# A change to a kernel

A Trainium2 kernel in raw Bass. Each change is traced through the code before it is run; then its result is given, and at the end why.

## The inputs

From the reference program:

~~~python
kernel_name = 'mk_xattn_ffn_d1_seqx_r4_6466b8'
~~~

The reference program's inputs, by name, type and shape:

~~~text
x: float32 [16, 128, 512]
ctx_2048: float32 [16, 128, 512]
L0_xattn_Wq: float32 [512, 512]
L0_xattn_Wk: float32 [128, 512]
L0_xattn_Wv: float32 [128, 512]
L0_xattn_Wfc: float32 [512, 512]
L0_xattn_bfc: float32 [512]
L0_ffn_w_gating: float32 [2, 512, 2048]
L0_ffn_w_linear: float32 [2048, 512]
~~~

## The kernel

This version passes the check below. Parts that the changes do not touch are left out, as marked.

~~~python
from contextlib import ExitStack
import concourse.bass as bass
from concourse import mybir
F32 = mybir.dt.float32
F32R = mybir.dt.float32r
F16 = mybir.dt.float16
BF16 = mybir.dt.bfloat16
FP8 = mybir.dt.float8e4
ALU = mybir.AluOpType
ACT = mybir.ActivationFunctionType
AX_X = mybir.AxisListType.X
AX_XY = mybir.AxisListType.XY
P = 128
D = 512
KT = D // P
BATCHES = 16
SEQ = 128
NB = 4
TOK = NB * SEQ
BLOCKS = BATCHES // NB
HEADS, GROUPS, HD = 32, 8, 16
HPG = HEADS // GROUPS
PAIRS = GROUPS // 2
HIDDEN = 2048
HT = HIDDEN // P
EPS = 1e-5
FP8_MAX = 240.0
NEG, ONE, QUARTER = -1.0, 1.0, HD ** -0.5
TILES = NB * GROUPS
LAG = 3
PBUF = LAG + 1
VPARTS = 3
VW = VPARTS * HD + 1
UHEADS = 2 * HPG
USES = HEADS // UHEADS
CHUNK = 1024
MAX_ROWS = 4
SROWS = 96
W_KV, W_Q, W_FC, W_GATE, W_LIN = 0, 1, 3, 5, 5 + HT
CHUNKS = W_LIN + HT // 2
LIN_PIECES_FIRST = [(0, 5), (5, 9), (9, 11), (11, 12), (12, 13), (13, 14), (14, 16), (0, 0)]
LIN_PIECES = [(0, 0), (0, 2), (2, 4), (4, 6), (6, 9), (9, 12), (12, 16), (0, 0)]
W_PLACES = 6
W_PLACES_LATE = (0, 1, 4)
W_SLOTS = 15
W_LAG = 4
W_BEFORE_MOVES = [(W_PLACES, 9), (9, 12), (12, W_SLOTS)]
W_AT_QUERY = [(5, 7), (7, 8), (8, 9), (9, 12)]
SLOTS = TILES + LAG + 1
K_MOVES = PAIRS * 3
Q_MOVES = 3
SCORE_ORDER = {
    True: [b_s for pair in range(PAIRS - 1) for b_s in ((0, 2 * pair), (0, 2 * pair + 1), (1, 2 * pair))]
    + [(0, GROUPS - 2), (0, GROUPS - 1), (1, GROUPS - 2)] + [(1, s) for s in range(1, GROUPS, 2)]
    + [(b, s) for b in range(2, NB) for s in range(GROUPS)],
    False: [(b, s) for b in range(NB) for s in range(GROUPS)],
}
BESIDE = {
    True: {0: 2, 1: 1, 2: 2, 3: 1, 4: 2, 5: 1, 6: 2, 7: 1, 8: 2, 9: 2, 10: 2},
    False: {4: 2, 5: 2, 6: 2, 7: 2, 8: 0, 9: 0, 10: 2, 11: 2, 12: 2, 13: 2, 14: 2, 15: 2},
}
IN_SLOT = {
    True: {n: 1 for n in (0, 2, 3, 4, 6, 7, 8, 9, 10, 11, 12, 13, 14, 15)},
    False: {n: 1 for n in (2, 3, 4, 6, 7, 8, 9, 10, 11, 12, 13, 14)},
}
MAX_BESIDE = {True: 7, False: 9}
NEGATED_IN_SLOT = {True: {7: 2, 16: 3}, False: {7: 2, 15: 3}}
MAX_IN_SLOT = {True: {2: 1, 9: 2, 17: 3}, False: {2: 1, 9: 2, 17: 3}}
def score_table(first):
    order, n, beside, in_slot, before = SCORE_ORDER[first], 0, {}, {}, {}
# ... lines 71 to 76 left out
    for slot in range(TILES):
        if slot in MAX_IN_SLOT[first]:
            before[MAX_IN_SLOT[first][slot]] = n
        k = IN_SLOT[first].get(slot, 0)
        in_slot[slot] = order[n:n + k]
        n += k
    assert n == TILES
    return beside, in_slot, before
SCORES = {first: score_table(first) for first in (True, False)}
LAST_STEPS = ([(u, 0, 2) for u in range(3)] + [(u, 0, 3) for u in range(3, 7)]
              + [(u, 2, NB) for u in range(3)] + [(u, 3, NB) for u in range(3, 7)]
              + [(u, 0, NB) for u in range(7, HT)])
LAST_TURN_OUT, LAST_X2, LAST_PROJECT_OUT, LAST_RESIDUAL, LAST_NORM2, LAST_X2_2 = 1, 2, 2, 3, 5, 6
LAST_LIN = [(0, HT - 3), (HT - 3, HT)]
TURN_OUT, OUT_PARTS = 13, 14
PROJECT_OUT = {16: (0, 1), 17: (1, 2), 18: (2, 3), 19: (3, 4)}
RESIDUAL, NORM2, TURN_X2 = 20, 22, 24
DOWN_OUT, FINISH = 7, 8
CONTEXT_IN_SLOT = {17: 0, 18: 1, 19: 2, 23: 3}
STATS_IN_SLOT = {21: 0, 25: 1, 26: 2, 27: 3}
K_SLOT = TILES
def xattn_ffn_kernel(nc, x_d, ctx_d, w_d, bfc_d, out_d):
    ctx = ExitStack()
    with ctx:
        def sb(name, shape, dt):
            return ctx.enter_context(nc.sbuf_tensor(name, shape, dt))
        def shared(first, second):
            with ExitStack() as inner:
                a = [inner.enter_context(nc.sbuf_tensor(*s)) for s in first]
            b = [ctx.enter_context(nc.sbuf_tensor(*s)) for s in second]
            return a + b
        def sem(name):
            return ctx.enter_context(nc.semaphore(name))
        wk = sb("wk", [P, 2, KT, P], F32R)
        wv = sb("wv", [P, KT, 2, P], F32R)
        wq = sb("wq", [P, 2, KT, D], F32R)
        wfc = sb("wfc", [P, 2, KT, D], F32R)
        wgate8 = sb("wgate8", [P, HT, KT, 2, P], FP8)
        wlin8 = sb("wlin8", [P, HT, D], FP8)
        bias = sb("bias", [P, D], F32)
        ident = sb("ident", [P, P], F32)
        max_sel = sb("max_sel", [P, 2, P], F32)
        half_neg = sb("half_neg", [P, NB], F32)
        stage, act8 = shared([("stage", [P, 2, CHUNK], F32)], [("act8", [P, HT, TOK], FP8)])
        stage2 = sb("stage2", [P, CHUNK], F32)
        xin = sb("xin", [P, NB, D], F32)
        x1 = sb("x1", [P, NB, D], F32)
        xn2 = sb("xn2", [P, D], F32)
        cin, khl = shared([("cin", [P, KT, TOK], F32)], [("khl", [P, 2, 2, TOK], F32R)])
        cq = sb("cq", [P, 2, KT, TOK], F32R)
        xT, p32, phi, plo = shared(
            [("xT", [P, 2, KT, TOK], F32R)],
# ... lines 129 to 141 left out
        orec = sb("orec", [P, 2, UHEADS], F32)
        ao = sb("ao", [P, D], F32)
        stage3, aoT = shared([("stage3", [P, CHUNK], F32)], [("aoT", [P, 2, KT, P], F32R)])
        x2T = sb("x2T", [P, KT, TOK], FP8)
# ... lines 146 to 154 left out
        bank = [ctx.enter_context(nc.psum_tensor(f"bank{i}", [P, D], F32)) for i in range(8)]
        A, T, O, G = bank[0:2], bank[2:4], bank[4:6], bank[6:8]
# ... lines 157 to 161 left out
        x_in = [sem(f"x_in{b}") for b in range(NB)]
        x1_in = [sem(f"x1_in{b}") for b in range(NB)]
        c_in = sem("c_in")
        w_in = [sem(f"w_in{i}") for i in range(W_PLACES)]
        b_in = sem("b_in")
        k_stacked = sem("k_stacked")
        q_stacked = [sem(f"q_stacked{p}") for p in range(PAIRS)]
        m_stacked = [sem(f"m_stacked{i}") for i in range(2)]
        stored = [sem(f"stored{b}") for b in range(NB)]
        parity_ok = sem("parity_ok")
        filled = sem("filled")
        consts = sem("consts")
        w_hi = sem("w_hi")
        w_used = sem("w_used")
        sel_in = sem("sel_in")
        c_hi, c_lo = sem("c_hi"), sem("c_lo")
        stat1, mv1_ok, var1_ok, rstd1_ok, xn_ok = (
            sem("stat1"), sem("mv1_ok"), sem("var1_ok"), sem("rstd1_ok"), sem("xn_ok"))
        xT_done, xT_hi, xT_lo = sem("xT_done"), sem("xT_hi"), sem("xT_lo")
        k_done, k_hi, k_lo = sem("k_done"), sem("k_hi"), sem("k_lo")
        v_done, v_half, v_sum, v_hi, v_rest, v_mid, v_ok = (
            sem("v_done"), sem("v_half"), sem("v_sum"), sem("v_hi"), sem("v_rest"), sem("v_mid"), sem("v_ok"))
        q_done, q_hi, q_lo = sem("q_done"), sem("q_hi"), sem("q_lo")
        xb_ok = sem("xb_ok")
        s_done, max_ok, mhi_ok, mneg_ok, mT_done, mrow_ok = (
            sem("s_done"), sem("max_ok"), sem("mhi_ok"), sem("mneg_ok"), sem("mT_done"), sem("mrow_ok"))
        st_done, p32_ok, phi_ok, plo_ok = sem("st_done"), sem("p32_ok"), sem("phi_ok"), sem("plo_ok")
        pv_done, osum_ok, orec_ok, ao_ok = sem("pv_done"), sem("osum_ok"), sem("orec_ok"), sem("ao_ok")
        aoT_done, aoT_hi, aoT_lo, fc_done = sem("aoT_done"), sem("aoT_hi"), sem("aoT_lo"), sem("fc_done")
        x1_ok, stat2, mv2_ok, var2_ok, rstd2_ok, xn2_ok, x2T_done, x2T_ok = (
            sem("x1_ok"), sem("stat2"), sem("mv2_ok"), sem("var2_ok"), sem("rstd2_ok"), sem("xn2_ok"),
            sem("x2T_done"), sem("x2T_ok"))
        gate_done, ff_done, gate_ok, ff_ok, gelu_ok, prod_ok, act_ok = (
            sem("gate_done"), sem("ff_done"), sem("gate_ok"), sem("ff_ok"), sem("gelu_ok"), sem("prod_ok"),
            sem("act_ok"))
        lin_done, y_ok, out_ok = sem("lin_done"), sem("y_ok"), sem("out_ok")
        def tok(b):
            return slice(b * SEQ, (b + 1) * SEQ)
        def place_of(c):
            return c % W_PLACES if c < W_SLOTS else W_PLACES_LATE[c % len(W_PLACES_LATE)]
        def slot_chunk(n):
            c = W_SLOTS + n // 2
            return c if n >= 0 and n % 2 == 0 and c < CHUNKS else None
        def chunk_place(c):
            p = place_of(c)
            if p < 2:
                return stage[:, p, :]
            if p < 4:
                return x1[:, 2 * p - 4:2 * p - 2, :].rearrange("p b n -> p (b n)")
            return stage2[:, :] if p == 4 else stage3[:, :]
        def chunk_in(c):
            return w_in[place_of(c)], 16 * sum(place_of(e) == place_of(c) for e in range(c + 1))
        def is_first(t):
            return isinstance(t, int) and t == 0
        def position(t, i, s):
            return SCORE_ORDER[is_first(t)].index((i, s))
        block = ctx.enter_context(nc.Block())
        @block.sync
        def _(sp):
            def load_chunk(c):
                before = [e for e in range(c) if place_of(e) == place_of(c)]
                if before:
                    sp.wait_ge(w_used, before[-1] + 1)
                sp.dma_start(chunk_place(c), w_d[c]).then_inc(chunk_in(c)[0], 16)
            def stack_k(t):
                sp.wait_ge(k_lo, 2 * (t + 1))
                for pair in range(PAIRS):
                    for slot, part in enumerate((0, 0, 1)):
                        sp.dma_start(ks[32 * slot:32 * slot + 32, pair, :, :].bitcast(F32),
                                     khl[32 * pair:32 * pair + 32, part, :, :].bitcast(F32)).then_inc(k_stacked, 16)
            def stack_q(t):
                sp.wait_ge(q_lo, HPG * (t + 1))
                for pair in range(PAIRS):
                    for slot, part in enumerate((0, 1, 0)):
                        sp.dma_start(qs[32 * slot:32 * slot + 32, pair, :, :].bitcast(F32),
                                     cq[32 * pair:32 * pair + 32, part, :, :].bitcast(F32)).then_inc(q_stacked[pair], 16)
            def stack_max(t, i):
                sp.wait_ge(mrow_ok, NB * t + i + 1)
                n = PAIRS * HPG
                for r in range(MAX_ROWS):
                    sp.dma_start(qs[SROWS + r:SROWS + r + 1, :, :, tok(i)].rearrange("o a j k -> o (a j) k").bitcast(F32),
                                 mrow[r * n:(r + 1) * n, i % 2, :].bitcast(F32)).then_inc(m_stacked[i % 2], 16)
            def store(f, i):
                sp.wait_ge(out_ok, NB * f + i + 1)
                sp.dma_start(out_d[f, i], x1[:, i, :]).then_inc(stored[i], 16)
            def next_input(t, i):
                sp.wait_ge(xn_ok, NB * t + i + 1)
                sp.dma_start(xin[:, i, :], x_d[t + 1, i]).then_inc(x_in[i], 16)
            def residual_input(t, i):
                if not is_first(t):
                    sp.wait_ge(stored[i], 16 * t)
                elif i == 0:
                    sp.wait_ge(w_used, W_SLOTS)
                sp.dma_start(x1[:, i, :], x_d[t, i]).then_inc(x1_in[i], 16)
            def moves(t, last):
                first = is_first(t)
                for stage_n, stack in enumerate((stack_k, stack_q, lambda t: stack_max(t, 0))):
                    if first:
                        for c in range(*W_BEFORE_MOVES[stage_n]):
                            load_chunk(c)
                    stack(t)
                if not last:
                    sp.wait_ge(k_stacked, 16 * K_MOVES * (t + 1))
                    sp.dma_start(cin[:, :, :], ctx_d[t + 1]).then_inc(c_in, 16)
                    for b in range(NB):
                        next_input(t, b)
                for n in range(SLOTS):
                    i, g = divmod(n, GROUPS)
                    if first and slot_chunk(n):
                        load_chunk(slot_chunk(n))
                    if n - 1 in MAX_IN_SLOT[first]:
                        stack_max(t, MAX_IN_SLOT[first][n - 1])
                    if g == 0 and i and not first:
                        store(t - 1, i - 1)
                    if g == 2 and 1 <= i < NB:
                        residual_input(t, i - 1)
                residual_input(t, NB - 1)
            for b in range(NB):
                sp.dma_start(xin[:, b, :], x_d[0, b]).then_inc(x_in[b], 16)
            load_chunk(W_KV)
            sp.dma_start(cin[:, :, :], ctx_d[0]).then_inc(c_in, 16)
            for c in range(W_KV + 1, W_PLACES):
                load_chunk(c)
            sp.dma_start(bias[:, :], bfc_d.partition_broadcast(P)).then_inc(b_in, 16)
            moves(0, False)
            with sp.Fori(1, BLOCKS - 1) as t:
                moves(t, False)
            moves(BLOCKS - 1, True)
            for i in range(NB):
                store(BLOCKS - 1, i)
            for i in range(NB):
                sp.wait_ge(stored[i], 16 * BLOCKS)
        @block.tensor
        def _(pe):
            def three(out, a, b, first, last):
                pe.matmul(out, a[1], b[0], start=first, stop=False)
                pe.matmul(out, a[0], b[1], start=False, stop=False)
                return pe.matmul(out, a[0], b[0], start=False, stop=last)
            def project_k(t):
                if is_first(t):
                    pe.wait_ge(w_used, W_KV + 1)
                else:
                    pe.wait_ge(mrow_ok, NB * t)
                for k in range(KT):
                    pe.wait_ge(c_lo, KT * t + k + 1)
                    mm = three(k_bank[:, :], [wk[:, p, k, :] for p in range(2)], [cq[:, p, k, :] for p in range(2)],
                               k == 0, k == KT - 1)
                mm.then_inc(k_done, 1)
            def project_v(t):
                if not is_first(t):
                    pe.wait_ge(orec_ok, NB * USES * t)
                for b in range(NB):
                    out = O[b // 2][:, 2 * P * (b % 2):2 * P * (b % 2) + 2 * P]
                    for k in range(KT):
                        for part in (1, 0):
                            mm = pe.matmul(out, cq[:, part, k, tok(b)], wv[:, k, :, :].rearrange("p a n -> p (a n)"),
                                           start=k == 0 and part == 1, stop=k == KT - 1 and part == 0)
                    if b % 2:
                        mm.then_inc(v_done, 1)
# ... lines 321 to 334 left out
            def project_q(t, j):
                if j == 0:
                    pe.wait_ge(xT_lo, NB * t + NB)
                    pe.wait_ge(k_lo, 2 * (t + 1))
                    if is_first(t):
                        pe.wait_ge(w_used, W_Q + 2)
                if j >= 2:
                    pe.wait_ge(q_lo, HPG * t + j - 1)
                for k in range(KT):
                    mm = three(A[j % 2][:, :], [wq[:, p, k, j * P:(j + 1) * P] for p in range(2)],
                               [xT[:, p, k, :] for p in range(2)], k == 0, k == KT - 1)
                mm.then_inc(q_done, 1)
# ... lines 347 to 362 left out
            def turn_max(t, i):
                pe.wait_ge(mneg_ok, NB * t + i + 1)
                pe.wait_ge(max_ok, TILES * t + SCORES[is_first(t)][2][i])
                pe.transpose(A[0][:, 0:P], mneg[:, :].bitcast(F32), ident[:, :]).then_inc(mT_done, 1)
            def scores_t(t, n):
                i, g = divmod(n, GROUPS)
                if g == 0:
                    pe.wait_ge(m_stacked[i % 2], 16 * MAX_ROWS * (NB // 2 * t + i // 2 + 1))
                    if is_first(t) and i == 0:
                        pe.wait_ge(sel_in, 1)
                if n >= 2:
                    pe.wait_ge(phi_ok, TILES * t + n - 1)
                pe.matmul(T[n % 2][:, :], ks[0:SROWS + MAX_ROWS, g // 2, g % 2, tok(i)],
                          qs[0:SROWS + MAX_ROWS, g // 2, :, tok(i)], start=True, stop=True).then_inc(st_done, 1)
            def weigh_values(t, n):
                i, g = divmod(n, GROUPS)
# ... lines 379 to 384 left out
                for j in range(HPG):
                    c = (HPG * (n % 2) + j) * VW
                    out = O[m % 2][:, c:c + VW]
                    pe.matmul(out, plo[:, n % PBUF, tok(j)], vt[:, i, g, :], start=True, stop=False)
                    mm = pe.matmul(out, phi[:, n % PBUF, tok(j)], vt[:, i, g, :], start=False, stop=True)
                mm.then_inc(pv_done, 1)
            def turn_out(t, i):
                pe.wait_ge(ao_ok, USES * (NB * t + i + 1))
                if i:
                    pe.wait_ge(x1_ok, NB * t + i)
                elif not is_first(t):
                    pe.wait_ge(ff_ok, HT * t)
                for k in range(KT):
                    mm = pe.transpose(G[1][:, k * P:(k + 1) * P], ao[:, k * P:(k + 1) * P], ident[:, :])
                mm.then_inc(aoT_done, 1)
            def project_out(t, i, lo=0, hi=KT):
                if lo == 0:
                    pe.wait_ge(aoT_lo, NB * t + i + 1)
                    if is_first(t) and i == 0:
                        pe.wait_ge(w_used, W_FC + 2)
                for k in range(lo, hi):
                    mm = three(G[1][:, :], [aoT[:, p, k, :] for p in range(2)], [wfc[:, p, k, :] for p in range(2)],
                               k == 0, k == KT - 1)
                if hi == KT:
                    mm.then_inc(fc_done, 1)
            def turn_x2(t, i, last=False):
                if i == 0:
                    pe.wait_ge(max_ok, TILES * (t + 1) - 1)
                elif i == 1:
                    pe.wait_ge(x2T_ok, NB * t + 1)
                elif last:
                    pe.wait_ge(phi_ok, TILES * (t + 1))
                elif i == 2:
                    pe.wait_ge(xT_lo, NB * (t + 1) + 1)
                pe.wait_ge(xn2_ok, NB * t + i + 1)
                for k in range(KT):
                    mm = pe.transpose((last_x2_bank if last else x2_bank)[i][:, k * P:(k + 1) * P], xn2[:, k * P:(k + 1) * P], ident[:, :])
                mm.then_inc(x2T_done, 1)
            turn, free = pe.alloc_register("turn"), pe.alloc_register("free")
            def in_register(value, register=turn):
                if isinstance(value, int):
                    return value
                pe.reg_mov(register, value)
                return register
            def up_gate(f, u):
                count = in_register(HT * f + u if u else NB * f + NB)
                pe.wait_ge(w_used, W_LIN)
                pe.wait_ge(gate_ok if u else x2T_ok, count)
                for k in range(KT):
                    mm = pe.matmul(G[0][:, :], wgate8[:, u, k, 0, :], x2T[:, k, :], start=k == 0, stop=k == KT - 1)
                mm.then_inc(gate_done, 1)
            def up_ff(f, u):
                if u:
                    count = in_register(HT * f + u)
                    pe.wait_ge(w_used, W_LIN)
                    pe.wait_ge(ff_ok, count)
                for k in range(KT):
                    mm = pe.matmul(G[1][:, :], wgate8[:, u, k, 1, :], x2T[:, k, :], start=k == 0, stop=k == KT - 1)
                mm.then_inc(ff_done, 1)
# ... lines 444 to 485 left out
            def last_down(f, i, lo, hi):
                if i == 0:
                    pe.wait_ge(act_ok, HT * f + len(LAST_STEPS) - HT + hi)
                elif i >= 2 and lo == 0:
                    pe.wait_ge(y_ok, NB * f + i - 1)
                for h in range(lo, hi):
                    mm = pe.matmul(T[i % 2][:, :], act8[:, h, tok(i)], wlin8[:, h, :], start=h == 0, stop=h == HT - 1)
                if hi == HT:
                    mm.then_inc(lin_done, 1)
# ... lines 495 to 574 left out
        def _(act):
            def weight_hi(c, pairs):
                act.wait_ge(*chunk_in(c))
                for dst, src in pairs:
                    ins = act.copy(dst, src)
                ins.then_inc(w_hi, 1)
            def context_hi(t, k):
                if k == 0:
                    act.wait_ge(c_in, 16 * (t + 1))
                    if not is_first(t):
                        for pair in range(PAIRS):
                            act.wait_ge(q_stacked[pair], 16 * Q_MOVES * t)
                act.copy(cq[:, 0, k, :], cin[:, k, :]).then_inc(c_hi, 1)
            def values_half(t):
                for h in range(2):
                    act.wait_ge(v_done, 2 * t + h + 1)
                    act.copy(vhalf[:, 2 * h:2 * h + 2, :],
                             O[h][:, :].rearrange("p (b a n) -> p b a n", b=2, a=2)[:, :, 1, :]).then_inc(v_half, 1)
            def values_hi(t):
                act.wait_ge(v_sum, 2 * t + 2)
                act.copy(vt[:, :, :, 0:HD], vsum[:, :, :].rearrange("p b (g d) -> p b g d", g=GROUPS)).then_inc(v_hi, 1)
            def values_mid(t):
                act.wait_ge(v_rest, t + 1)
                act.copy(vt[:, :, :, HD:2 * HD],
                         vrest[:, :, :].rearrange("p b (g d) -> p b g d", g=GROUPS)).then_inc(v_mid, 1)
            def xT_high(t, b):
                act.wait_ge(xT_done, NB * t + b + 1)
                if b == 0 and not is_first(t):
                    act.wait_ge(pv_done, TILES * t)
                act.copy(xT[:, 0, :, tok(b)], x_bank[b][:, :].rearrange("p (k n) -> p k n", k=KT)).then_inc(xT_hi, 1)
            def keys_hi(t):
                act.wait_ge(k_done, t + 1)
                if is_first(t):
                    act.wait_ge(parity_ok, 1)
                if not is_first(t):
                    act.wait_ge(k_stacked, 16 * K_MOVES * t)
                for a in range(2):
                    act.activation(khl[:, 0, a, :], k_bank[:, :], ACT.Identity, scale=parity[:, a:a + 1]).then_inc(k_hi, 1)
            def queries_hi(t, j):
                act.wait_ge(q_done, HPG * t + j + 1)
                act.copy(cq[:, 0, j, :], A[j % 2][:, :]).then_inc(q_hi, 1)
            def max_rows(t, i):
                act.wait_ge(mT_done, NB * t + i + 1)
                act.copy(mrow[:, i % 2, :], A[0][0:64, 0:P]).then_inc(mrow_ok, 1)
            def weights(t, n):
                act.wait_ge(st_done, TILES * t + n + 1)
                if n >= PBUF:
                    act.wait_ge(plo_ok, TILES * t + n - PBUF + 1)
                act.activation(p32[:, n % PBUF, :], T[n % 2][:, :], ACT.Exp, scale=QUARTER).then_inc(p32_ok, 1)
                if n >= PBUF:
                    act.wait_ge(pv_done, TILES * t + n - PBUF + 1)
                act.activation(phi[:, n % PBUF, :], T[n % 2][:, :], ACT.Exp, scale=QUARTER).then_inc(phi_ok, 1)
            def out_hi(t, i):
                if is_first(t) and i == 0:
                    act.wait_ge(w_used, W_SLOTS)
                act.wait_ge(aoT_done, NB * t + i + 1)
                act.copy(aoT[:, 0, :, :], G[1][:, :].rearrange("p (k n) -> p k n", k=KT)).then_inc(aoT_hi, 1)
            turn = act.alloc_register("turn")
            def x2_out(t, i, last=False):
                count = NB * t + i + 1
                if not isinstance(count, int):
                    act.reg_mov(turn, count)
                    count = turn
                act.wait_ge(consts, 1)
                act.wait_ge(x2T_done, count)
                act.activation(x2T[:, :, tok(i)], (last_x2_bank if last else x2_bank)[i][:, :].rearrange("p (k n) -> p k n", k=KT), ACT.Copy,
                               saturate=False).then_inc(x2T_ok, 1)
            def up_out(f, step, lo=0, hi=NB, last=False):
                cols = slice(lo * SEQ, hi * SEQ)
                gate_bank, ff_bank = last_up[step % 2] if last else G
                b = step % 2
                act.wait_ge(gate_done, HT * f + step + 1)
                if step >= 2:
                    act.wait_ge(prod_ok, HT * f + step - 1)
                if step == 0:
                    act.wait_ge(v_ok, f + 2 if not (isinstance(f, int) and f == BLOCKS - 1) else BLOCKS)
                act.copy(gate[:, b, cols], gate_bank[:, cols]).then_inc(gate_ok, 1)
                act.wait_ge(ff_done, HT * f + step + 1)
                act.copy(ff[:, b, cols], ff_bank[:, cols]).then_inc(ff_ok, 1)
                act.wait_ge(gate_ok, HT * f + step + 1)
                act.activation(gate[:, b, cols], gate[:, b, cols], ACT.Gelu_apprx_tanh).then_inc(gelu_ok, 1)
            def gelu_table():
                act.activation(spare[:, :], parity[:, 0:1], ACT.Gelu_apprx_tanh)
            def down_out(f, i, src=G[0]):
                act.wait_ge(lin_done, NB * f + i + 1)
                if i:
                    act.wait_ge(out_ok, NB * f + i)
                act.copy(y[:, :], src[:, :]).then_inc(y_ok, 1)
            def select_rows():
                act.wait_ge(consts, 1)
                for pair in range(PAIRS):
                    for b in range(NB):
                        ins = act.copy(ks[SROWS:P, pair, :, tok(b)], max_sel[SROWS:P, :, :])
                ins.then_inc(sel_in, 1)
            def square_hi(c, w, h):
                weight_hi(c, [(w[:, 0, 2 * h:2 * h + 2, :], chunk_place(c).rearrange("p (k n) -> p k n", k=2))])
            def step(t, last):
                first = is_first(t)
                if first:
                    for k in range(KT):
                        context_hi(t, k)
                    for b in range(NB):
                        xT_high(t, b)
                    square_hi(W_Q, wq, 0)
                    square_hi(W_Q + 1, wq, 1)
                    keys_hi(t)
                    square_hi(W_FC, wfc, 0)
                    square_hi(W_FC + 1, wfc, 1)
                    values_half(t)
                else:
                    xT_high(t, 3)
                    values_half(t)
                    out_hi(t - 1, NB - 1)
                    x2_out(t - 1, NB - 2)
                values_hi(t)
                values_mid(t)
                if not first:
                    gelu_table()
                for j in range(HPG):
                    queries_hi(t, j)
                    if j == 2 and not first:
                        x2_out(t - 1, NB - 1)
                if first:
                    select_rows()
                for u in range(HT):
                    if not first:
                        up_out(t - 1, u)
                    if u == MAX_BESIDE[first]:
                        max_rows(t, 0)
                for n in range(SLOTS):
                    i, g = divmod(n, GROUPS)
                    if n in MAX_IN_SLOT[first]:
                        max_rows(t, MAX_IN_SLOT[first][n])
                    for b in range(NB - 1):
                        if n == GROUPS * b + OUT_PARTS:
                            out_hi(t, b)
                    if n < TILES:
                        weights(t, n)
                    for b in range(NB):
                        if n == GROUPS * b + DOWN_OUT and not first:
                            down_out(t - 1, b)
                    for b in range(NB - 2):
                        if n == GROUPS * b + TURN_X2:
                            x2_out(t, b)
                    if n in CONTEXT_IN_SLOT and not last:
                        context_hi(t + 1, CONTEXT_IN_SLOT[n])
                    if not last:
                        if n == K_SLOT:
                            keys_hi(t + 1)
                        if n > TILES:
                            xT_high(t + 1, n - TILES - 1)
                if last:
                    gelu_table()
            half = KT * P
            weight_hi(W_KV, [(wk[:, 0, :, :], chunk_place(W_KV)[:, 0:half].rearrange("p (k n) -> p k n", k=KT)),
                             (wv[:, :, 0, :], chunk_place(W_KV)[:, half:2 * half].rearrange("p (k n) -> p k n", k=KT))])
            step(0, False)
            with act.Fori(1, BLOCKS - 1) as t:
                step(t, False)
# ... lines 734 to 746 left out
        def _(dve):
            def low(dst, src, high):
                return dve.tensor_tensor(dst, src, high.bitcast(F32), ALU.subtract)
            def weight_lo(c, triples):
                dve.wait_ge(w_hi, c + 1)
                for dst, src, high in triples:
                    ins = low(dst, src, high)
                ins.then_inc(w_used, 1)
            def square_lo(c, w, h):
                rows = slice(2 * h, 2 * h + 2)
                weight_lo(c, [(w[:, 1, rows, :], chunk_place(c).rearrange("p (k n) -> p k n", k=2), w[:, 0, rows, :])])
            def weight_fp8(c):
                dve.wait_ge(*chunk_in(c))
                if c < W_LIN:
                    dst = wgate8[:, c - W_GATE, :, :, :].rearrange("p k a n -> p (k a n)")
                else:
                    h = 2 * (c - W_LIN)
                    dst = wlin8[:, h:h + 2, :].rearrange("p h n -> p (h n)")
                dve.tensor_scalar(dst, chunk_place(c), FP8_MAX, -FP8_MAX, ALU.min, ALU.max,
                                  saturate=False).then_inc(w_used, 1)
            def chunk(c):
                if c < W_GATE:
                    square_lo(c, wfc, c - W_FC)
                else:
                    weight_fp8(c)
            def context_lo(t, k):
                dve.wait_ge(c_hi, KT * t + k + 1)
                low(cq[:, 1, k, :], cin[:, k, :], cq[:, 0, k, :]).then_inc(c_lo, 1)
            turn = dve.alloc_register("turn")
            def norm_stats(t, b):
                count = NB * t + b + 1
                dve.wait_ge(x_in[b], 16 * (t + 1))
                dve.bn_stats(bn1[:, b, :], xin[:, b, :]).then_inc(stat1, 1)
                if not isinstance(count, int):
                    dve.reg_mov(turn, count)
                    count = turn
                dve.wait_ge(consts, 1)
                dve.wait_ge(stat1, count)
                dve.bn_aggr(mv1[:, b, :], bn1[:, b, :]).then_inc(mv1_ok, 1)
                dve.wait_ge(mv1_ok, count)
                dve.tensor_scalar(var1[:, b:b + 1], mv1[:, b, 1:2], EPS, None, ALU.add).then_inc(var1_ok, 1)
            def norm_apply(t, b):
                dve.wait_ge(rstd1_ok, NB * t + b + 1)
                if b == 0 and not is_first(t):
                    dve.wait_ge(st_done, TILES * t)
                dve.tensor_scalar(xn[:, b, :], xin[:, b, :], mv1[:, b, 0:1], rstd1[:, b:b + 1],
                                  ALU.subtract, ALU.mult).then_inc(xn_ok, 1)
            def keys_lo(t):
                if is_first(t):
                    dve.wait_ge(parity_ok, 1)
                dve.wait_ge(k_hi, 2 * (t + 1))
                for a in range(2):
                    dve.scalar_tensor_tensor(khl[:, 1, a, :], k_bank[:, :], parity[:, a:a + 1], khl[:, 0, a, :].bitcast(F32),
                                             ALU.mult, ALU.subtract).then_inc(k_lo, 1)
            def values_sum(t):
                for h in range(2):
                    dve.wait_ge(v_half, 2 * t + h + 1)
                    dve.tensor_tensor(vsum[:, 2 * h:2 * h + 2, :],
                                      O[h][:, :].rearrange("p (b a n) -> p b a n", b=2, a=2)[:, :, 0, :],
                                      vhalf[:, 2 * h:2 * h + 2, :], ALU.add).then_inc(v_sum, 1)
            def xT_low(t, b):
                dve.wait_ge(xT_hi, NB * t + b + 1)
                low(xT[:, 1, :, tok(b)], x_bank[b][:, :].rearrange("p (k n) -> p k n", k=KT),
                    xT[:, 0, :, tok(b)]).then_inc(xT_lo, 1)
            def queries_lo(t, j):
                dve.wait_ge(q_hi, HPG * t + j + 1)
                low(cq[:, 1, j, :], A[j % 2][:, :], cq[:, 0, j, :]).then_inc(q_lo, 1)
            def maxima(t, i, s):
                pair, j0 = s // 2, 2 * (s % 2)
                n = position(t, i, s)
                dve.wait_ge(s_done, TILES * t + n + 1)
                dve.tensor_reduce(mx[:, i % 2, :, pair, j0:j0 + 2].rearrange("p a j -> p j a"),
                                  A[(n + 1) % 2][:, :].rearrange("p (j a k) -> p j a k", j=2, a=2),
                                  AX_X, ALU.max).then_inc(max_ok, 1)
            def negated(t, i):
                flat = mx[:, i % 2, :, :, :].rearrange("p a r j -> p (a r j)")
                dve.wait_ge(max_ok, TILES * t + position(t, i, GROUPS - 1) + 1)
                if i or not is_first(t):
                    dve.wait_ge(mT_done, NB * t + i)
                dve.tensor_scalar(mneg[:, 0:HEADS], flat, NEG, None, ALU.mult).then_inc(mhi_ok, 1)
                dve.wait_ge(mhi_ok, NB * t + i + 1)
                dve.scalar_tensor_tensor(mneg[:, HEADS:2 * HEADS], flat, NEG, mneg[:, 0:HEADS].bitcast(F32),
                                         ALU.mult, ALU.subtract).then_inc(mneg_ok, 1)
            def sums(t, m):
                b = m % 2
                o = O[b][:, 0:UHEADS * VW].rearrange("p (h c) -> p h c", h=UHEADS)
                dve.wait_ge(pv_done, TILES * t + 2 * m + 2)
                dve.tensor_reduce(osum[:, b, :].rearrange("p (h d) -> p h d", h=UHEADS),
                                  o[:, :, 0:VPARTS * HD].rearrange("p h (a d) -> p h d a", a=VPARTS),
                                  AX_X, ALU.add).then_inc(osum_ok, 1)
                dve.reciprocal(orec[:, b, :].rearrange("p (h o) -> p h o", o=1), o[:, :, VW - 1:VW]).then_inc(orec_ok, 1)
            def divide(t, m):
                i, u = divmod(m, USES)
                b = m % 2
                if u == 0 and not (is_first(t) and i == 0):
                    dve.wait_ge(aoT_done, NB * t + i)
                dve.wait_ge(orec_ok, NB * USES * t + m + 1)
                dve.tensor_tensor(ao[:, u * P:(u + 1) * P].rearrange("p (h d) -> p h d", h=UHEADS),
                                  osum[:, b, :].rearrange("p (h d) -> p h d", h=UHEADS),
                                  orec[:, b, :].rearrange("p (h o) -> p h o", o=1).broadcast_to([P, UHEADS, HD]),
                                  ALU.mult).then_inc(ao_ok, 1)
            def out_lo(t, i):
                dve.wait_ge(aoT_hi, NB * t + i + 1)
                low(aoT[:, 1, :, :], G[1][:, :].rearrange("p (k n) -> p k n", k=KT), aoT[:, 0, :, :]).then_inc(aoT_lo, 1)
            def residual(t, i):
                dve.wait_ge(fc_done, NB * t + i + 1)
                dve.wait_ge(xb_ok, NB * t + i + 1)
                dve.tensor_tensor(x1[:, i, :], x1[:, i, :], G[1][:, :], ALU.add).then_inc(x1_ok, 1)
                dve.wait_ge(x1_ok, NB * t + i + 1)
                dve.bn_stats(bn2[:, :], x1[:, i, :]).then_inc(stat2, 1)
                dve.wait_ge(consts, 1)
                dve.wait_ge(stat2, NB * t + i + 1)
                dve.bn_aggr(mv2[:, :], bn2[:, :]).then_inc(mv2_ok, 1)
                dve.wait_ge(mv2_ok, NB * t + i + 1)
                dve.tensor_scalar(var2[:, :], mv2[:, 1:2], EPS, None, ALU.add).then_inc(var2_ok, 1)
            def norm2_apply(t, i):
                dve.wait_ge(rstd2_ok, NB * t + i + 1)
                dve.tensor_scalar(xn2[:, :], x1[:, i, :], mv2[:, 0:1], rstd2[:, 0:1],
                                  ALU.subtract, ALU.mult).then_inc(xn2_ok, 1)
            def product(f, step, lo=0, hi=NB):
                cols = slice(lo * SEQ, hi * SEQ)
                dve.wait_ge(gelu_ok, HT * f + step + 1)
                if step >= 2:
                    dve.wait_ge(act_ok, HT * f + step - 1)
                dve.tensor_tensor(prod[:, step % 2, cols], gate[:, step % 2, cols], ff[:, step % 2, cols],
                                  ALU.mult).then_inc(prod_ok, 1)
            def act_fp8(f, u, step=None, lo=0, hi=NB):
                step = u if step is None else step
                cols = slice(lo * SEQ, hi * SEQ)
                dve.wait_ge(w_used, CHUNKS)
                dve.wait_ge(prod_ok, HT * f + step + 1)
                dve.tensor_scalar(act8[:, u, cols], prod[:, step % 2, cols], FP8_MAX, -FP8_MAX, ALU.min, ALU.max,
                                  saturate=False).then_inc(act_ok, 1)
            def finish(f, i):
                dve.wait_ge(y_ok, NB * f + i + 1)
                dve.tensor_tensor(x1[:, i, :], x1[:, i, :], y[:, :], ALU.add).then_inc(out_ok, 1)
            def step(t, last):
                first = is_first(t)
                beside, in_slot, _ = SCORES[first]
                if first:
                    dve.wait_ge(consts, 1)
                    dve.tensor_reduce(parity[:, :], ident[:, :].rearrange("p (k a d) -> p a k d", k=PAIRS, a=2),
                                      AX_XY, ALU.add).then_inc(parity_ok, 1)
                    for b in range(NB):
                        norm_stats(t, b)
# ... lines 892 to 904 left out
                    chunk(W_FC + 1)
                else:
                    xT_low(t, 3)
                    values_sum(t)
# ... lines 909 to 917 left out
                        norm2_apply(t - 1, NB - 1)
                for u in range(HT):
                    for i, s in beside[u][:1]:
                        maxima(t, i, s)
                    if u and not first:
                        product(t - 1, u - 1)
                        act_fp8(t - 1, u - 1)
                    for i, s in beside[u][1:]:
                        maxima(t, i, s)
                    if (0, GROUPS - 1) in beside[u]:
                        negated(t, 0)
                    if first and u == HT - 1:
                        for c in range(W_AT_QUERY[-1][1], W_SLOTS):
                            chunk(c)
                    if u == HT - 1:
                        negated(t, 1)
                if not first:
                    product(t - 1, HT - 1)
                    act_fp8(t - 1, HT - 1)
                for n in range(SLOTS):
                    i, g = divmod(n, GROUPS)
                    m, odd = divmod(n - LAG - 2, 2)
                    for b in range(NB - 2):
                        if n == GROUPS * b + NORM2:
                            norm2_apply(t, b)
# ... lines 943 to 983 left out
            def keys_values_lo():
                weight_lo(W_KV, [(wk[:, 1, :, :], kv[0], wk[:, 0, :, :]), (wv[:, :, 1, :], kv[1], wv[:, :, 0, :])])
# ... lines 986 to 990 left out
            for n, (u, lo, hi) in enumerate(LAST_STEPS):
                product(f, n, lo, hi)
                act_fp8(f, u, n, lo, hi)
                if n == LAST_TURN_OUT - 1:
                    out_lo(f, NB - 1)
                if n == LAST_RESIDUAL:
                    residual(f, NB - 1)
                if n == LAST_NORM2:
                    norm2_apply(f, NB - 1)
            for i in range(NB):
                finish(f, i)
        @block.gpsimd
        def _(pool):
            def rstd(dst, var, n):
                return pool.tensor_tensor(dst, var, half_neg[:, 0:n], ALU.pow)
            def norm_rstd(t, b):
                pool.wait_ge(var1_ok, NB * t + b + 1)
                rstd(rstd1[:, b:b + 1], var1[:, b:b + 1], 1).then_inc(rstd1_ok, 1)
            def norm2_rstd(t, i):
                pool.wait_ge(var2_ok, NB * t + i + 1)
                rstd(rstd2[:, :], var2[:, :], 1).then_inc(rstd2_ok, 1)
            def values_rest(t):
                rest = vrest[:, :, :].rearrange("p b (g d) -> p b g d", g=GROUPS)
                pool.wait_ge(v_hi, t + 1)
                pool.tensor_tensor(rest, vsum[:, :, :].rearrange("p b (g d) -> p b g d", g=GROUPS),
                                   vt[:, :, :, 0:HD], ALU.subtract).then_inc(v_rest, 1)
            def values_low(t):
                rest = vrest[:, :, :].rearrange("p b (g d) -> p b g d", g=GROUPS)
                pool.wait_ge(v_mid, t + 1)
                pool.tensor_tensor(vt[:, :, :, 2 * HD:3 * HD], rest, vt[:, :, :, HD:2 * HD],
                                   ALU.subtract).then_inc(v_ok, 1)
            def weights_lo(t, n):
                pool.wait_ge(phi_ok, TILES * t + n + 1)
                pool.tensor_tensor(plo[:, n % PBUF, :], p32[:, n % PBUF, :], phi[:, n % PBUF, :],
                                   ALU.subtract).then_inc(plo_ok, 1)
            def add_bias(t, i):
                if is_first(t) and i == 0:
                    pool.wait_ge(b_in, 16)
                pool.wait_ge(x1_in[i], 16 * (t + 1))
                pool.tensor_tensor(x1[:, i, :], x1[:, i, :], bias[:, :], ALU.add).then_inc(xb_ok, 1)
            def step(t, last):
                first = is_first(t)
                if first:
                    for b in range(NB):
                        norm_rstd(t, b)
                values_rest(t)
                if not first:
                    norm2_rstd(t - 1, NB - 1)
                values_low(t)
                for n in range(SLOTS):
                    i, g = divmod(n, GROUPS)
                    if n < TILES:
                        weights_lo(t, n)
                    if g == 4 and 1 <= i < NB:
                        add_bias(t, i - 1)
                    for b in range(NB - 2):
                        if n == GROUPS * b + RESIDUAL:
                            norm2_rstd(t, b)
                    if n == TILES + 3:
                        norm2_rstd(t, NB - 2)
                    if n in STATS_IN_SLOT and not last:
                        norm_rstd(t + 1, STATS_IN_SLOT[n])
                add_bias(t, NB - 1)
            pool.memset(ident[:, :], 0.0).then_inc(filled, 1)
            pool.memset(max_sel[:, :, :], 0.0).then_inc(filled, 1)
            pool.memset(mneg[:, :].bitcast(F32), 0.0)
            pool.memset(vt[:, :, :, VW - 1:VW], 1.0)
            pool.memset(half_neg[:, :], -0.5)
            pool.wait_ge(filled, 2)
            pool.affine_select(out=ident[:, :], in_=ident[:, :], compare_op=ALU.not_equal, fill=1.0, base=0,
                               pattern=[[-1, P]], channel_multiplier=1).then_inc(filled, 1)
            pool.wait_ge(filled, 3)
            rows = max_sel[SROWS:P, :, :]
            pool.affine_select(out=rows, in_=rows, compare_op=ALU.not_equal, fill=1.0, base=0,
                               pattern=[[-1, 2], [0, P]], channel_multiplier=1).then_inc(filled, 1)
            pool.wait_ge(filled, 4)
            pool.affine_select(out=rows, in_=rows, compare_op=ALU.not_equal, fill=1.0, base=-2,
                               pattern=[[-1, 2], [0, P]], channel_multiplier=1).then_inc(consts, 1)
            pool.wait_ge(consts, 1)
            step(0, False)
            with pool.Fori(1, BLOCKS - 1) as t:
                step(t, False)
            step(BLOCKS - 1, True)
            norm2_rstd(BLOCKS - 1, NB - 1)
def kernel(**inputs):
    import numpy as np
    import concourse.bacc as bacc
    from concourse.bass_utils import run_bass_kernel_spmd
    def host(name):
        return np.asarray(inputs[name])
    x = host("x").reshape(BLOCKS, NB, SEQ, D)
    ctx = host("ctx_2048").reshape(BLOCKS, TOK, KT, P).transpose(0, 3, 2, 1)
# ... lines 1083 to 1096 left out
    arrays = {f"in_{k}": np.ascontiguousarray(v) for k, v in arrays.items()}
    nc = bacc.Bacc("TRN2", target_bir_lowering=False, num_devices=1)
    args = [nc.dram_tensor(k, v.shape, mybir.dt.from_np(v.dtype), kind="ExternalInput").ap() for k, v in arrays.items()]
    out = nc.dram_tensor("out", (BLOCKS, NB, SEQ, D), F32, kind="ExternalOutput").ap()
# ... lines 1101 to 1104 left out
~~~

## The check

Each version is built for the chip and then run in the instruction-level simulator with its race detector on. The run must end, and the outputs must be finite and agree with the reference within bounds. A version can fail by a data race, a semaphore race, a deadlock, NaN or inf, wrong values, a read of memory that it has not written, or a refusal by the build. The simulator fills memory that was never written with NaN and refuses most reads of bytes that still belong to an earlier tile.

## Change 1, to the kernel above

~~~diff
--- before.py
+++ after.py
@@ -86,7 +86,7 @@
 LAST_STEPS = ([(u, 0, 2) for u in range(3)] + [(u, 0, 3) for u in range(3, 7)]
               + [(u, 2, NB) for u in range(3)] + [(u, 3, NB) for u in range(3, 7)]
               + [(u, 0, NB) for u in range(7, HT)])
-LAST_TURN_OUT, LAST_X2, LAST_PROJECT_OUT, LAST_RESIDUAL, LAST_NORM2, LAST_X2_2 = 1, 2, 2, 3, 5, 6
+LAST_TURN_OUT, LAST_X2, LAST_PROJECT_OUT, LAST_RESIDUAL, LAST_NORM2, LAST_X2_2 = 0, 1, 1, 2, 3, 5
 LAST_LIN = [(0, HT - 3), (HT - 3, HT)]
 TURN_OUT, OUT_PARTS = 13, 14
 PROJECT_OUT = {16: (0, 1), 17: (1, 2), 18: (2, 3), 19: (3, 4)}
~~~

### Trace

1. One hunk alters the six tail positions. LAST_TURN_OUT goes from 1 to 0, LAST_X2 from 2 to 1, LAST_PROJECT_OUT from 2 to 1, LAST_RESIDUAL from 3 to 2, LAST_NORM2 from 5 to 3 and LAST_X2_2 from 6 to 5. They place turn_out, out_hi, out_lo, project_out, residual, norm2_apply and x2 work of batch NB-1 in the last block's feed-forward. Buffers and bank: ao, aoT, G[1], x1[:, 3, :], xn2, x2T. Semaphores: aoT_done, aoT_hi, aoT_lo, fc_done, x1_ok, var2_ok, rstd2_ok, xn2_ok, x2T_done, x2T_ok. No shape changes.

2. LAST_TURN_OUT in the vector tail. BLOCKS = 16 / 4 = 4, so f = 3. The loop is `for n, (u, lo, hi) in enumerate(LAST_STEPS):`, and inside it stands `if n == LAST_TURN_OUT - 1: out_lo(f, NB - 1)`. LAST_STEPS has 3 + 4 + 3 + 4 + 9 = 23 entries, so n runs from 0 to 22.
   - Before: LAST_TURN_OUT - 1 = 0, so out_lo(3, 3) is issued after product and act_fp8 of n = 0.
   - After: LAST_TURN_OUT - 1 = -1. Trip n = 0 tests 0 == -1, n = 11 tests 11 == -1, n = 22 tests 22 == -1. None is true, so this call is never emitted.

3. Does anything else issue out_lo(3, 3)? The only printed call is that one. The passing code must issue each out_lo exactly once for the count, since `aoT_lo` is waited on at NB * t + i + 1. Blocks 0, 1 and 2 supply four each, 12 in all; block 3 supplies batches 0 to 2 in its step, making 15. The tail call makes 16. The calls inside the vector step are in left-out lines, but the diff does not alter those lines, and they do not use the LAST_ names as far as printed. If the step already issued a batch 3 call for block 3, the passing version would have issued a second one in its tail, with `dve.wait_ge(aoT_hi, 16)` and a write of aoT beside it. The symmetric scalar step is printed: out_hi for b in range(NB - 1), and `out_hi(t - 1, NB - 1)` only in the following block. That supports a total of 15.

4. Who needs the sixteenth? `project_out(t, i)` at lo == 0 has `pe.wait_ge(aoT_lo, NB * t + i + 1)`, which for t = 3, i = 3 is 12 + 3 + 1 = 16. With aoT_lo at 15, TensorE stops there. Its tail driver is left out, so its exact place cannot be seen, but the wait belongs to the printed function.

5. Does the vector side depend on that projection? LAST_RESIDUAL is now 2, so at n = 2 the queue issues `residual(f, NB - 1)`. It begins with `dve.wait_ge(fc_done, NB * t + i + 1)`, again 16. fc_done rises only in `if hi == KT: mm.then_inc(fc_done, 1)` of project_out. The sixteenth rise follows the aoT_lo wait of step 4, which nothing fulfils. If the hidden driver had instead dropped project_out through the new constants, fc_done would stay at 15 and the same wait would hang. Either reading ends with VectorE blocked at n = 2.

6. Could TensorE or ScalarE free it? out_lo runs only on VectorE, and aoT_lo's increment is attached to its subtract, `low(aoT[:, 1, :, :], ...).then_inc(aoT_lo, 1)`. No other printed increment of aoT_lo exists. The Trainium skill, on debugging hangs, names an unsatisfiable set of semaphore waits as a usual cause of a kernel that never returns, which is this shape.

7. Downstream: product and act_fp8 for n >= 3, norm2_apply(3, 3) and all of `finish(f, i)` lie behind the blocked residual in the vector queue. out_ok therefore stays at 12. The sync queue waits in store(3, 0) for `out_ok` >= 13 and never ends. GpSimd's `norm2_rstd(BLOCKS - 1, NB - 1)` waits for var2_ok = 16, also unmet.

8. LAST_NORM2 = 3: norm2_apply waits for `rstd2_ok` 16, which closes its data order after residual; it is merely unreached. LAST_X2 and LAST_X2_2 have uses only in left-out lines, which cannot be judged. Is a bank race met before the hang? G[1] in the tail is written by turn_out, whose wait on `x1_ok` NB * t + i = 15 covers the earlier residual. aoT's low half keeps batch 2's data, but the projection that would read it is held by the wait, so no wrong value is consumed. The last up-projection banks come from last_up_step, left out.

9. Weighing: the missing out_lo is certain on every schedule, because it is dropped when the Python loop is unrolled. The outcome expected is a vector queue waiting for fc_done 16 while TensorE waits for aoT_lo 16. A race in the unseen TensorE tail is only possible. The forecast is a deadlock.

Verdict before the run: it deadlocks (chance of passing: 2 in 100).

### Result

The version deadlocked.

~~~text
DeadlockException: Deadlock detected!
simulate(): machine quiescent with 30 timeline(s) still parked — deadlock:
  core 0 I-3327: parked on SemWait { wait: SyncWait { sync_type: semaphore, id: 173, ant_name: Some("aoT_lo"), wait_mode: sem_ge_imm, wait_value: Some(16), wait_reg: None }, receive_overhead_ns: 29 }
  core 0 I-393: parked on SemWait { wait: SyncWait { sync_type: semaphore, id: 192, ant_name: Some("out_ok"), wait_mode: sem_ge_imm, wait_value: Some(13), wait_reg: None }, receive_overhead_ns: 0 }
  core 0 I-4762: parked on SemWait { wait: SyncWait { sync_type: semaphore, id: 183, ant_name: Some("gate_done"), wait_mode: sem_ge_imm, wait_value: Some(51), wait_reg: None }, receive_overhead_ns: 4 }
  core 0 I-6253: parked on SemWait { wait: SyncWait { sync_type: semaphore, id: 187, ant_name: Some("gelu_ok"), wait_mode: sem_ge_imm, wait_value: Some(51), wait_reg: None }, receive_overhead_ns: 11 }
  core 0 I-6795: parked on SemWait { wait: SyncWait { sync
~~~

## Trying a fix

Steps 2 to 4 hold: out_lo(3, 3) is never emitted, so TensorE's I-3327 parks on aoT_lo at 16. ScalarE waits for gate_done 51 and VectorE for gelu_ok 51, the third entry of LAST_STEPS; sync waits for out_ok 13. The message is cut after that.

~~~diff
--- before.py
+++ after.py
@@ -992,5 +992,5 @@
                 product(f, n, lo, hi)
                 act_fp8(f, u, n, lo, hi)
-                if n == LAST_TURN_OUT - 1:
+                if n == LAST_TURN_OUT:
                     out_lo(f, NB - 1)
                 if n == LAST_RESIDUAL:
~~~

With LAST_TURN_OUT at 0, the test holds at n = 0. The sixteenth aoT_lo then comes after product and act_fp8 of n = 0, the same place in the vector queue as in the passing kernel, and still behind the aoT_hi wait. All six new positions stay. The new risk is in the left-out tails: the earlier projection, residual or x2 work may meet a bank or buffer still in use, which the deadlock hid. The printed order looks sound. Chance of passing: 77 in 100.

The patched version passed the check.

The run confirms that the missing increment was the fault and that the six new positions, with the left-out tails that use them, pass the check; the patched version was not run on a chip. The patch cures it and adds no wait that the passing kernel lacks. All six constants stay, but `out_lo` itself remains after `act_fp8` of n = 0, so that call is not moved earlier. Testing `n == LAST_TURN_OUT` ahead of `product` would move it, untested, and depends on `out_hi`'s left-out place.

## Why change 1 failed

The rule that decides the case comes from the code: a count can be reached only if every increment it includes is emitted, and an increment behind a Python test, such as the sixteenth `aoT_lo`, is emitted only if that test holds when the Python loop is unrolled. Before the change `LAST_TURN_OUT - 1` was 0, the first index of `enumerate(LAST_STEPS)`, so the test still held once. The Trainium skill on debugging hangs lists unsatisfiable semaphore waits as a cause of a hang, so a chip would hang too (not run).

The trace in hindsight. Step 2 decided it, and steps 3 and 4 gave the counts 15 and 16.

Step 5 is false in "Either reading ends with VectorE blocked at n = 2" on `fc_done`. In trip n = 2 `product` comes before `residual`, and the message shows `gelu_ok` 51 = 48 + 2 + 1, so `residual` is not reached. Step 7's "lie behind the blocked residual" has the same error, since `product(f, 2)` is already parked. Step 9's "a vector queue waiting for fc_done 16" should read `gelu_ok` 51. Step 8's `last_up_step` is not a printed name; the printed `up_out` takes its banks from `last_up`. Step 1 gives all the x2 work to batch NB-1, which no printed line supports: the uses of `LAST_X2` are left out, and in the passing version it stood at 2, before that batch's residual at 3, so it more likely serves batch NB-2.

Step 3 rested partly on left-out vector lines; the patched version, which adds only the missing call, passed and bears the count out. The place of `project_out` in the TensorE tail stays unprinted, but `gate_done` 51 unmet puts it before step 2's gate finishes. The race that step 9 held possible in the unseen tail was not reported in the patched version.

To carry over. When a schedule constant is moved earlier, check each equality test on the loop index, such as `n == CONSTANT - 1`, against the range of that index, because a value outside it, here -1, silently drops the call and its increment. Then follow the order inside the trip to see which wait really parks each queue.
